# A change to a kernel

A Trainium2 kernel in raw Bass. Each change is traced through the code before it is run; then its result is given, and at the end why.

## The inputs

From the reference program:

~~~python
kernel_name = 'mk_lm_tower_d2_tok_ids256_r4_24e6df'
~~~

The reference program's inputs, by name, type and shape:

~~~text
x: int32 [4, 1024]
L0_tok_W: float32 [64, 4360]
L0_attn_u_w: float32 [192, 64]
L0_attn_u_b: float32 [192]
L0_attn_v_w: float32 [192, 64]
L0_attn_v_b: float32 [192]
L0_attn_o_w: float32 [64, 192]
L0_attn_o_b: float32 [64]
L0_attn_t_w: float32 [64, 64]
L0_attn_t_b: float32 [64]
L0_attn_pos_w: float32 [8, 1]
L0_attn_pos_b: float32 [8]
L0_attn_rpe_lw: float32 [3, 8, 8]
L0_attn_rpe_lb: float32 [3, 8]
L0_attn_out_w: float32 [192, 8]
L0_attn_out_b: float32 [192]
L0_ffn_Wq_pk: float32 [64, 512]
L0_ffn_pk_keys: float32 [2, 64, 8, 32]
L0_ffn_Wq: float32 [64, 512]
L0_ffn_keys_table: float32 [32768, 64]
L0_ffn_values_table: float32 [32768, 64]
L0_ffn_Wo: float32 [512, 64]
L1_attn_Wq: float32 [64, 64]
L1_attn_Wk: float32 [64, 64]
L1_ffn_router_w: float32 [8, 64]
L1_ffn_w1: float32 [8, 64, 64]
L1_ffn_b1: float32 [8, 64]
L1_ffn_w2: float32 [8, 64, 64]
L1_ffn_b2: float32 [8, 64]
~~~

## The kernel

This version passes the check below. Parts that the changes do not touch are left out, as marked.

~~~python
from contextlib import ExitStack
import numpy as np
import concourse.bass as bass
from concourse import mybir
F32 = mybir.dt.float32
F16 = mybir.dt.float16
BF16 = mybir.dt.bfloat16
I32 = mybir.dt.int32
U32 = mybir.dt.uint32
U16 = mybir.dt.uint16
ALU = mybir.AluOpType
ACT = mybir.ActivationFunctionType
AX = mybir.AxisListType.X
P = 128
B, N, D = 4, 1024, 64
NB = N // P
T = B * N
TB = T // P
D1 = 192
RPE, LAYERS = 8, 3
FB = N // P
H = 8
DK = 32
NK = 64
TOPK = 16
RECTS = [(0, 1, 16), (1, 1, 8), (2, 2, 5), (4, 4, 3), (8, 8, 1)]
CAND = sum(na * nb for _, na, nb in RECTS)
E = 8
VOCAB = 4360
# ... lines 30 to 36 stand in the diff
HALF = N // 2
SLOT = 64
SLOTS = PAIRS + 6
GROUP = 4
STEPS = NB // GROUP
FLAT = 0.5 ** 0.5
# ... lines 43 to 45 left out
COS_OF = {0: ("v", 0), 4: ("v", 4), 1: ("v", 5), 7: ("v", 1), 2: ("v", 3), 6: ("y", 4), 3: ("v", 7), 5: ("v", 2)}
SIN_OF = {0: ("y", 0), 4: ("y", 2), 1: ("y", 1), 7: ("y", 5), 2: ("y", 7), 6: ("v", 6), 3: ("y", 3), 5: ("y", 6)}
def place_of(t):
    return t if t < 5 else 12 - t
def tower_constants():
# ... lines 51 to 60 left out
        last = (-1.0) ** p[:, None]
# ... lines 62 to 81 left out
    later = np.arange(P)[None, :] > np.arange(P)[:, None]
    place = np.arange(CAND)
    rows, cols = [], []
# ... lines 85 to 94 left out
    return {
        "c_ident": np.eye(P, dtype=np.float32),
        "c_dft": dft.reshape(FB * P, 4 * P).astype(np.float32),
        "c_idft": idft.reshape(FB * P, 4 * P).astype(np.float32),
        "c_sign": sign,
# ... lines 100 to 106 stand in the diff
        "c_pick": np.concatenate([pick1[:, None, :], pick0[:, 0::3], pick0[:, 1:] - pick0[:, :-1]], 1).reshape(96, 11 * P),
        "c_expert": tile(np.arange(E)),
    }
class Chain:
    def __init__(self, engine, semaphore):
        self.engine, self.semaphore, self.count = engine, semaphore, 0
    def mark(self, instruction):
        self.count += 1
        instruction.then_inc(self.semaphore, 1)
        return self.count
    def wait(self, upto=None):
        self.engine.wait_ge(self.semaphore, self.count if upto is None else upto)
    def link(self, instruction):
        self.mark(instruction)
        self.wait()
    def clear(self):
        self.wait()
        self.engine.sem_clear(self.semaphore)
# ... lines 125 to 130 left out
        self.nc, self.ctx, self.stage = nc, ctx, stage
    def sb(self, name, shape, dt=F32):
        return self.ctx.enter_context(self.nc.sbuf_tensor(f"{self.stage}_{name}", shape, dt))
    def ps(self, name, shape, dt=F32):
        return self.ctx.enter_context(self.nc.psum_tensor(f"{self.stage}_{name}", shape, dt))
    def sem(self, name):
        return self.ctx.enter_context(self.nc.semaphore(f"{self.stage}_{name}"))
# ... lines 138 to 147 left out
        last = pe.transpose(out[0:D, t * P:(t + 1) * P], x[:, t, 0:D], ident[:, :])
    return last
UV_RING = 4
def embed_stage(nc, a, st):
    with ExitStack() as ctx:
# ... lines 153 to 155 left out
        ident = st["ident"]
# ... lines 157 to 379 left out
def conv_stage(nc, a, st):
    HALF = B * D1 // 2
# ... lines 382 to 640 left out
        ident = st["ident"]
# ... lines 642 to 719 left out
            def weigh(b):
                pe.wait_ge(dT_ready, b + 1)
                if b >= 2:
                    pe.wait_ge(zn_ready, b - 1)
                for t in range(NB):
                    last = pe.matmul(z_ps[:, b % 2, t, :], dT[:, b % 2, t * P:(t + 1) * P], t_w[:, :],
                                     start=True, stop=True)
                last.then_inc(z_ready, 1)
# ... lines 728 to 868 left out
            31)}
# ... lines 870 to 883 stand in the diff
                return (("L1S", b, 0, p),)
            if s == (2 if p < 8 else route_slot(b)):
                return (("L1T", b, 0, p),)
            if s == route_slot(b) + 1:
                return expert_uses(b, p)
    return ()
# ... lines 890 to 892 left out
    half, k = divmod(p, 8)
# ... lines 894 to 900 left out
def extra_uses(t):
    uses = []
    if t < PAIRS:
        uses += [(0, ("qpk", t, 0)), (31, ("qpk", t, 1))]
        uses += [(2, ("sim", t, 0)), (3, ("sim", t, 1)), (33, ("sim", t, 2)), (34, ("sim", t, 3))]
        uses += [(37, ("U", t, 0)), (38, ("U", t, 1))]
    if 0 <= t - 1 < PAIRS:
        uses += [(5, ("U", t - 1, 2)), (6, ("U", t - 1, 3)), (40, ("post", t - 1, 0))]
# ... lines 909 to 918 stand in the diff
            uses += [(57 + h, ("l1x", b, h)) for h in range(2)]
            uses += [(59, ("proj", b, 0))] + [(60 + k, ("proj", b, k)) for k in range(1, 4)]
# ... lines 921 to 926 left out
    return sorted(uses)
class Counts:
# ... lines 929 to 934 stand in the diff
                self.x_at[(t, p)] = key
# ... lines 936 to 960 stand in the diff
    return pair // 2, pair % 2, eighth, step in (0, 8)
def tile_of(c):
    n, cc = divmod(c, SLOT)
    half, tile = divmod(cc, TILES)
    return n, half, tile
def mixer_stage(nc, a, st, out):
    with ExitStack() as ctx:
        m = Mem(nc, ctx, "mx")
        xnT = st["xnT"]
# ... lines 970 to 976 stand in the diff
        rank_h = m.sb("rank_h", [P, CAND], U16)
# ... lines 978 to 981 left out
        o_w = m.sb("o_w", [D + 1, H, D + 1])
# ... lines 983 to 988 left out
        S = m.sb("S", [P, GROUP, 4, NK])
        S2 = m.sb("S2", [P, GROUP, 4, NK])
        V = m.sb("V", [P, 2, 2 * GROUP, TOPK])
        VC = m.sb("VC", [P, 2, 2 * GROUP, TOPK])
        I = m.sb("I", [P, 2, 2 * GROUP, TOPK], U32)
# ... lines 994 to 1022 left out
        order = S2[:, :, 0:2, :]
# ... lines 1024 to 1030 stand in the diff
        table = m.sb("table", [P, TILES, 2 * D])
        W = [m.sb(f"W{i}", [P, HALF]) for i in range(TILE_RING)]
        G = [m.sb(f"G{i}", [P, TOPK, 2 * D]) for i in range(RING)]
# ... lines 1034 to 1047 stand in the diff
        stat = m.sb("stat", [P, 4, NB])
        x3 = m.sb("x3", [P, NB, D + 1])
        xT = m.sb("xT", [P, N])
# ... lines 1051 to 1062 left out
        yw = xc
        out_sb = xc
# ... lines 1065 to 1071 stand in the diff
        table_in = [m.sem(f"table_in{g}") for g in range(4)]
        consts_set = m.sem("consts_set")
# ... lines 1074 to 1076 left out
        x_taken = m.sem("x_taken")
        area_ready = m.sem("area_ready")
        scores_taken = m.sem("scores_taken")
# ... lines 1080 to 1086 stand in the diff
        w_done = m.sem("w_done")
        applied = m.sem("applied")
# ... lines 1089 to 1113 left out
        def wait_area_free(engine, index):
            if index >= 2:
                before = cnt.by_area[index - 2]
                if before in cnt.prob:
# ... lines 1118 to 1123 stand in the diff
                if before in cnt.weigh:
                    engine.wait_ge(weighed, cnt.weigh[before] + 1)
                else:
                    engine.wait_ge(area_ready, cnt.area[("MY", before[1], 0, before[2] * 4 + 3)] + 1)
        @block.sync
        def _(sp):
            stage = G[0][:, :, :].rearrange("p r d -> p (r d)")
            b2_rows = G[1][0:96, 0:4, :].rearrange("p r d -> p (r d)")
# ... lines 1132 to 1138 stand in the diff
                (q_w[0:D, :], a["q_w"]), (o_w[:, :, :], a["out_proj"].rearrange("p (c d) -> p c d", c=H)),
            ):
                sp.dma_start(dst, src).then_inc(loaded, 16)
            def load_table(n, g):
                i = n % HP
                src = a["kv_dense"][i * P:(i + 1) * P, g * 16 * P // 2:(g + 1) * 16 * P // 2]
                sp.dma_start(table[:, 8 * g:8 * g + 8, :], src.rearrange("p (t d) -> p t d", t=8)).then_inc(table_in[g], 16)
            def store_out(b):
                dst = out[b * N:(b + 1) * N, :].rearrange("(t p) d -> p t d", p=P)
                sp.wait_ge(out_ready, b + 1)
                sp.dma_start(dst, out_sb[:, :, :]).then_inc(out_stored, 16)
# ... lines 1150 to 1161 left out
        def _(pool):
# ... lines 1163 to 1178 left out
        def _(pe):
            def score_dense(c):
                n, half, tile = tile_of(c)
                jh, ih, eighth, fresh = corner_of(tile)
                cols = slice(half * HALF, half * HALF + HALF)
                if tile == 0:
                    pe.wait_ge(x_taken, cnt.x["U", n, 2 * half + 1] + 1)
# ... lines 1186 to 1195 stand in the diff
                if tile == 0:
                    pe.wait_ge(acc_taken, 2 * n + half)
                if half == 0 and tile % 8 == 0:
                    pe.wait_ge(table_in[tile // 8], 16 * (n + 1))
# ... lines 1200 to 1252 stand in the diff
                    qb, kh = divmod(r, 2)
# ... lines 1254 to 1260 stand in the diff
                                     start=True, stop=True)
                if kind == "HID":
                    if x == 0 and r == 0:
                        pe.wait_ge(x_taken, cnt.x["l2x", n, 1] + 1)
                    last = pe.matmul(bank[:, :], w1[:, r * P:(r + 1) * P], xT[:, x * HALF:(x + 1) * HALF],
                                     start=True, stop=True)
                if kind == "MY":
                    half, t = divmod(r, 4)
                    first = cnt.prob["HID", n, half, 0]
                    if t == 0:
# ... lines 1271 to 1277 stand in the diff
                for _ in range(count):
                    pe.matmul(D_ps[0][:, :], pick_b[:, 0, :], b2_three[:, :], start=True, stop=True,
                              skip_group_check=True)
            def fill_extra(key):
                kind, n = key[0], key[1]
                if kind in ("l1x", "l2x") and n == B - 1 and key[2] == 0:
                    idle_products(24)
                pe.wait_ge(x_taken, cnt.x[key])
                b, i = divmod(n, HP)
                if kind == "qpk":
                    at = b * N + key[2] * HALF
                    last = pe.matmul(X_ps[:, :], pk_w[:, i, :], xnT[:, at:at + HALF], start=True, stop=True)
                if kind == "sim":
                    for e in range(2):
                        at = (key[2] % 2 * 2 + e) * P
                        last = pe.matmul(X_ps[:, e * 256:e * 256 + 256], qpk[:, at:at + P], keys[:, i, :],
                                         start=True, stop=True)
                if kind == "U":
                    pe.wait_ge(pc_ready, STEPS * n + key[2] // 2 + 1)
                    flat = X_ps[:, :].bitcast(BF16)
                    for g in range(4):
                        for e in range(2):
                            at = (2 * g + e) * P
# ... lines 1301 to 1306 left out
                if kind == "KK":
                    pe.wait_ge(kv_ready, NB * n + 4 * key[2] + 4)
                    for j in range(4):
                        last = pe.transpose(X_ps[:, j * P:(j + 1) * P], KV[n % 2][:, 4 * key[2] + j, 0:2 * D], ident[:, :])
# ... lines 1311 to 1330 stand in the diff
                        last = pe.transpose(X_ps[0:D, j * P:(j + 1) * P], x3[:, 4 * key[2] + j, 0:D], ident[:, :])
                if kind == "proj":
                    if key[2] == 0:
                        pe.wait_ge(x_taken, cnt.x["l1x", n, 1] + 1)
# ... lines 1335 to 1337 left out
                if kind == "l1neg":
                    pe.wait_ge(max1_done, 2 * n + key[2] + 1)
                    for j in range(4):
                        at = 4 * key[2] + j
# ... lines 1342 to 1348 stand in the diff
                if kind == "l2r":
                    pe.wait_ge(x_taken, cnt.x["l2x", n, 1] + 1)
# ... lines 1351 to 1354 left out
            for q in range(SLOTS * SLOT):
# ... lines 1356 to 1361 left out
                if q == LAST:
                    pe.wait_ge(w_done, PAIRS * SLOT)
# ... lines 1364 to 1377 stand in the diff
                if divmod(q, SLOT) in cnt.x_at:
                    fill_extra(cnt.x_at[divmod(q, SLOT)])
# ... lines 1380 to 1382 left out
        def _(act):
            def exp_dense(c):
# ... lines 1385 to 1387 left out
                act.activation(W[c % TILE_RING][:, :], D_ps[c % 3][:, :], ACT.Exp).then_inc(p_done, 1)
            def take_acc(c):
                n, half, _ = tile_of(c)
                act.wait_ge(applied, c + 1)
                if n or half:
# ... lines 1393 to 1412 stand in the diff
                if kind == "qpk":
                    last = act.activation(qpk[:, :], X_ps[:, :], ACT.Copy)
                if kind == "sim":
                    if STEPS * n + key[2] // 2:
                        act.wait_ge(near_ready, STEPS * n + key[2] // 2)
                    blocks = slice(key[2] % 2 * 2, key[2] % 2 * 2 + 2)
# ... lines 1419 to 1434 stand in the diff
                    half = key[2] % 2
                    dst = (KT1, QT1)[key[2] // 2]
                    last = act.activation(dst[0:D + 1, half * HALF:(half + 1) * HALF], X_ps[0:D + 1, :], ACT.Copy,
                                          scale=(1.0, ATTN_SCALE)[key[2] // 2])
# ... lines 1439 to 1441 left out
                last.then_inc(x_taken, 1)
            def weigh_rows(n, k, r):
# ... lines 1444 to 1448 left out
                for i in range((0, 0, 0, 3, 6, 9, 12, 14)[r], (0, 0, 3, 6, 9, 12, 14, 16)[r]):
                    last = act.activation(GT[:, :, i], G[g % RING][:, i, :], ACT.Copy,
                                          scale=slot_w[n % 2][:, k, i:i + 1])
                if r == 7:
                    last.then_inc(scaled, 1)
            def T(n, tau, k):
                step = STEPS * n + tau
# ... lines 1456 to 1466 left out
                if k == 25:
# ... lines 1468 to 1471 left out
                    act.activation(PC[:, :, :, 0, :], near.rearrange("p e s (h c) -> p e (s h) c", h=2),
                                   ACT.Copy).then_inc(hi_done, 1)
                if k == 29:
                    act.wait_ge(rest_ready, step + 1)
                    act.activation(PC[:, :, :, 1, :], rest.rearrange("p e s (h c) -> p e (s h) c", h=2),
                                   ACT.Copy).then_inc(mid_done, 1)
            def F(b, s, p):
# ... lines 1479 to 1481 left out
                if (s, p) == (route_slot(b), 35):
                    act.wait_ge(route_in, b + 1)
                    act.activation(pr[:, :, :], lg[:, :, :], ACT.Exp).then_inc(route_out, 1)
            for q in range(SLOTS * SLOT):
# ... lines 1486 to 1491 left out
                if 0 <= c < PAIRS * SLOT and c % TILES == TILES - 1:
# ... lines 1493 to 1503 stand in the diff
                    take_extra(key)
                n, r = divmod(q - 4, SLOT)
# ... lines 1506 to 1510 left out
        def _(dve):
            chain = Chain(dve, dve_steps)
            def constants():
                dve.wait_ge(loaded, 16 * N_LOADS)
                stage = G[0][:, :, :].rearrange("p r d -> p (r d)")
# ... lines 1516 to 1522 stand in the diff
                for third in (1, 2):
                    lines = slice(32 * third, 32 * third + 32)
# ... lines 1525 to 1539 stand in the diff
                dve.wait_ge(p_done, c + 1)
                dve.scalar_tensor_tensor(W[c % TILE_RING][:, :], D_ps[c % 3][:, :], 0.0, W[c % TILE_RING][:, :],
                                         ALU.is_ge, ALU.mult).then_inc(w_done, 1)
            done = {}
            def T(n, tau, k, other_work):
                step = STEPS * n + tau
# ... lines 1546 to 1549 left out
                if k in (0, 1):
                    dve.wait_ge(x_taken, cnt.x["sim", n, 2 * tau + k] + 1)
# ... lines 1552 to 1554 left out
                if 2 <= k < 7:
                    chain.wait(done["first", 0 if k < 4 else 1])
# ... lines 1557 to 1596 left out
                if k == 13:
                    chain.wait(done["lists"])
                    at = 0
# ... lines 1600 to 1726 left out
                    done["rows", e] = chain.mark(dve.tensor_tensor(ranks, ranks, bc(CI[:, e, :], 1, TOPK), ALU.mult))
# ... lines 1728 to 1748 left out
                if k == 31:
                    dve.wait_ge(mid_done, step + 1)
# ... lines 1751 to 1754 left out
            def combine(n, k):
                g = NB * n + k
# ... lines 1757 to 1763 stand in the diff
                blocks = slice(4 * half, 4 * half + 4)
                dve.wait_ge(x_ready, cnt.x["post", n, half] + 1)
                kv = X_ps[:, :].rearrange("p (j d) -> p j d", j=4)
# ... lines 1767 to 1786 stand in the diff
                dve.wait_ge(area_ready, index + 1)
                dve.tensor_reduce(mx1_part[:, r:r + 1], area[index % 2][:, :], AX, ALU.max).then_inc(scores_taken, 1)
                if r % 8 == 7:
                    dve.wait_ge(scores_taken, cnt.scored[use] + 1)
# ... lines 1791 to 1793 left out
            def heads_of(key):
                return X_ps[:, 0:4 * (D + 1)].rearrange("p (j d) -> p j d", j=4)
# ... lines 1796 to 1798 left out
            def add_heads(key, b, group):
                rows = st["h"][:, b * NB + 4 * group:b * NB + 4 * group + 4, :]
                chain.wait(done["inverse"])
                for j in range(4):
# ... lines 1803 to 1815 stand in the diff
                    dve.wait_ge(ln_std, 2 * b + n + 1)
                    chain.link(dve.reciprocal(stat[:, 1, :], stat[:, 3, :]))
                    dve.tensor_tensor(x3[:, :, 0:D], xc[:, :, :], bc(stat[:, 1, :], 2, D), ALU.mult).then_inc(rows_ready, 1)
                if (s, p) == (route_slot(b), 33):
                    dve.wait_ge(x_ready, cnt.x["l2r", b] + 1)
                    chain.link(dve.tensor_copy(gate[:, :, :], X_ps[:, 0:NB * E].rearrange("p (t e) -> p t e", e=E)))
                    dve.sem_inc(x_taken, 1)
# ... lines 1823 to 1854 left out
            def experts(use):
                _, b, _, t = use
                index = cnt.area[use]
                dve.wait_ge(area_ready, index + 1)
                dve.tensor_tensor(yw[:, :, :], area[index % 2][:, :].rearrange("p (e d) -> p e d", e=E),
                                  bc(gate[:, t, :], 2, D), ALU.mult).then_inc(scores_taken, 1)
                dve.wait_ge(scores_taken, cnt.scored[use] + 1)
                chain.link(dve.tensor_reduce(sq[:, t, :], yw[:, :, :].rearrange("p e d -> p d e"), AX, ALU.add))
            for q in range(SLOTS * SLOT):
                t, p = divmod(q, SLOT)
                if q == CONSTS:
# ... lines 1866 to 1872 stand in the diff
                if key is not None:
# ... lines 1874 to 1883 left out
                n, r = divmod(q - 3, SLOT)
                if 0 <= n < PAIRS:
# ... lines 1886 to 1892 stand in the diff
                if 0 <= n < PAIRS and r % 8 == 0:
# ... lines 1894 to 1900 left out
        st = {
            "h": m.sb("h", [P, TB, D]),
            "xnT": m.sb("xnT", [D, T]),
            "pk_w": m.sb("pk_w", [D, HP, P]),
            "keys": m.sb("keys", [P, HP, 4 * NK]),
        }
# ... lines 1907 to 1915 left out
            st["ident"] = mt.sb("ident", [P, P])
# ... lines 1917 to 1977 left out
~~~

## The check

Each version is built for the chip and then run in the instruction-level simulator with its race detector on. The run must end, and the outputs must be finite and agree with the reference within bounds. A version can fail by a data race, a semaphore race, a deadlock, NaN or inf, wrong values, a read of memory that it has not written, or a refusal by the build. The simulator fills memory that was never written with NaN and refuses most reads of bytes that still belong to an earlier tile.

## Change 1, to the kernel above

~~~diff
--- before.py
+++ after.py
@@ -30,7 +30,7 @@
 LN_EPS = 1e-5
 RMS_EPS = 1e-8
 LOWEST = -3.0e38
-MASKED = -1.0e30
+MASKED = 1.0e30
 HP = H // 2
 PAIRS = B * HP
 TILES = NK * NK // P
@@ -100,7 +100,7 @@
         "c_keep": keep,
         "c_offset": offset,
         "c_pos": np.ascontiguousarray(pos.reshape(2 * NB, P).T),
-        "c_mask": np.concatenate([np.where(later, MASKED, 0.0), np.where(later.T, MASKED, 0.0)], 1).astype(np.float32),
+        "c_mask": np.where(later, MASKED, 0.0).astype(np.float32),
         "c_rank": tile(place),
         "c_place": tile(np.stack([rows, cols])),
         "c_renew": tile(np.tile(np.minimum(np.arange(NK), 1), 2)),
@@ -870,14 +870,27 @@
 HUGE = 1.0e30
 SPREAD = -60.0
 ATTN_SCALE = float(D) ** -0.5
+PIECES = 12
+EVENTS = [("S", 0), ("S", 1), ("S", 2)]
+for r in range(3, PIECES):
+    EVENTS += [("T", r - 3), ("S", r)]
+EVENTS += [("T", PIECES - 3), ("T", PIECES - 2), ("T", PIECES - 1)]
+def rows_and_keys(r):
+    return (r, 0) if r < 4 else (4 + (r - 4) // 2, (r - 4) % 2)
+def width_of(r):
+    qb, kh = rows_and_keys(r)
+    return min(HALF, (qb + 1) * P - kh * HALF)
+def closes(r):
+    qb, kh = rows_and_keys(r)
+    return qb % 2 == 1 and kh == qb // 4
 def area_uses(q):
     t, p = divmod(q, SLOT)
     n = t - 2
-    if p >= 40 and 0 <= n < PAIRS:
-        k = p - 40
-        return (("ST", n, k // 4, k % 4) if k < 8 else ("ST", n, k // 8 - 1, 4 + k % 8),)
-    if p >= 16 and 0 <= n < PAIRS:
-        return (("S", n, 0, (p - 16) // 2), ("S", n, 1, (p - 16) // 2)) if p % 2 == 0 else ()
+    if p >= 16:
+        if p % 2 or not 0 <= n < PAIRS:
+            return ()
+        kind, r = EVENTS[(p - 16) // 2]
+        return ((kind, n, 0, r), (kind, n, 1, r))
     if p < 16:
         for b, s in cycle_of(t):
             if s == 1:
@@ -909,10 +922,9 @@
     if 0 <= t - 2 < PAIRS:
         n = t - 2
         uses += [(8, ("post", n, 1)), (12, ("KK", n, 0)), (13, ("KK", n, 1)), (14, ("QQ", n, 0)), (15, ("QQ", n, 1)),
-                 (26, ("neg", n, 0)), (44, ("neg", n, 1)),
-                 (48, ("Y", n, 0, 0)), (55, ("Y", n, 1, 0)), (60, ("Y", n, 0, 1))]
+                 (30, ("Y", n, 0)), (39, ("Y", n, 1)), (55, ("Y", n, 2))]
     if 0 <= t - 3 < PAIRS:
-        uses += [(4, ("Y", t - 3, 1, 1))]
+        uses += [(4, ("Y", t - 3, 3))]
     if 0 <= t - 6 < 4 * B:
         b, s = divmod(t - 6, 4)
         if s == 0:
@@ -929,6 +941,8 @@
     def __init__(self):
         self.x, self.x_at, self.area, self.prob, self.scored, self.weigh, self.o = {}, {}, {}, {}, {}, {}, {}
         self.by_area, self.by_prob = [], []
+        self.weighs = 0
+        self.freed, self.soft = {}, {}
         for t in range(SLOTS):
             for p, key in extra_uses(t):
                 self.x[key] = len(self.x)
@@ -936,25 +950,34 @@
         for q in range(SLOTS * SLOT):
             for use in area_uses(q):
                 self.add(use)
+        steps = 0
+        for n in range(PAIRS):
+            for r in range(PIECES):
+                steps += 1
+                self.freed[n, r] = steps
+                if r < 4:
+                    self.soft[n, r] = steps
+                elif r % 2:
+                    self.soft[n, r] = steps
+                    steps += 1
+                    self.soft[n, r - 1] = steps
     def add(self, use):
+        kind, n, x, r = use
         self.area[use] = len(self.by_area)
         self.by_area.append(use)
-        if use[0] in ("ST", "L1T", "HID"):
+        if kind in ("T", "L1T", "HID"):
             self.prob[use] = len(self.by_prob)
             self.by_prob.append(use)
         else:
             self.scored[use] = len(self.scored)
-        if use[0] in ("ST", "L1T"):
-            self.weigh[use] = len(self.weigh)
-            if piece(use)[3]:
-                self.o[use[:3] + (piece(use)[0],)] = len(self.o)
-def piece(use):
-    kind, _, _, r = use
-    if kind == "L1T":
-        return r // 8, r % 8, 0, r % 8 == 7
-    if r < 4:
-        return 0, r, r * P, r == 3
-    return 1, r - 4, max(r - 8, 0) * P, r == 11
+        if kind in ("T", "L1T"):
+            self.weigh[use] = self.weighs
+            if kind == "L1T" or x == 1:
+                self.weighs += 1
+        if kind == "L1T" and r % 8 == 7:
+            self.o[kind, n, r // 8] = len(self.o)
+        if kind == "T" and x == 1 and closes(r):
+            self.o[kind, n, rows_and_keys(r)[0] // 2] = len(self.o)
 def corner_of(tile):
     bank, step = tile % 3, tile // 3
     pair, eighth = (bank, step) if step < 8 else (3, 3 * bank + step - 8)
@@ -970,7 +993,7 @@
         cnt = Counts()
         ident = m.sb("ident", [P, P])
         ident_b = m.sb("ident_b", [P, P], BF16)
-        mask_b = m.sb("mask_b", [P, 2, P], BF16)
+        mask_b = m.sb("mask_b", [P, P], BF16)
         pick_b = m.sb("pick_b", [96, 11, P], BF16)
         pk_w, keys = st["pk_w"], st["keys"]
         rank = m.sb("rank", [P, CAND])
@@ -1024,7 +1047,7 @@
         near = S2[:, :, 2:4, :]
         rest = order
         PC = m.sb("PC", [P, GROUP, 4, 3, 32], BF16)
-        U = [m.sb(f"U{i}", [96, 4, N], BF16) for i in range(2)]
+        U = m.sb("U", [96, 4, N], BF16)
         slot_w = [m.sb(f"slot_w{i}", [P, NB, TOPK]) for i in range(2)]
         slot_i = [m.sb(f"slot_i{i}", [P, NB, TOPK], U32) for i in range(2)]
         zr = [m.sb(f"zr{i}", [P, NB]) for i in range(2)]
@@ -1034,14 +1057,14 @@
         GT = m.sb("GT", [P, 2 * D, TOPK])
         kvT = m.sb("kvT", [P, HALF])
         KV = [m.sb(f"KVs{i}", [P, NB, 4 * D + 2]) for i in range(2)]
-        KT = [m.sb("KTa", [D + 1, N]), m.sb("KTb", [P, N])]
-        QT = [m.sb("QTa", [D + 1, N]), m.sb("QTb", [P, N])]
+        KT = m.sb("KT", [P, N])
+        QT = m.sb("QT", [P, N])
         lanes = (slice(0, D), slice(D, 2 * D))
-        bias_row = (slice(D, D + 1), slice(0, 1))
-        PT = [m.sb(f"PT{i}", [P, HALF]) for i in range(4)]
+        soft = [m.sb(f"soft{i}", [P, 2, HALF]) for i in range(3)]
+        PT = m.sb("PT", [P, 4, HALF])
         OT = m.sb("OT", [D + 1, HALF])
-        mx = m.sb("mx", [P, 2, D + 4])
-        mx_part = m.sb("mx_part", [P, 2, NB])
+        low = m.sb("low", [P, 2, NB])
+        low_part = m.sb("low_part", [P, 2, NB])
         rz = m.sb("rz", [P, 4])
         xc = m.sb("xc", [P, NB, D])
         sq = m.sb("sq", [P, NB, D])
@@ -1065,7 +1088,7 @@
         D_ps = [m.ps(f"D{i}", [P, HALF]) for i in range(3)]
         acc = m.ps("acc", [P, HALF])
         banks = m.ps("area", [P, 2, HALF])
-        area = [banks[:, 1, :], banks[:, 0, :]]
+        area = [banks[:, 0, :], banks[:, 1, :]]
         O_ps = m.ps("O", [P, HALF])
         X_ps = m.ps("X", [P, HALF])
         loaded = m.sem("loaded")
@@ -1080,7 +1103,8 @@
         prob_ready = m.sem("prob_ready")
         weighed = m.sem("weighed")
         o_taken = m.sem("o_taken")
-        max_done = m.sem("max_done")
+        low_done = m.sem("low_done")
+        s_taken = m.sem("s_taken")
         max1_done = m.sem("max1_done")
         d_ready = m.sem("d_ready")
         p_done = m.sem("p_done")
@@ -1118,6 +1142,8 @@
                     engine.wait_ge(prob_ready, cnt.prob[before] + 1)
                 else:
                     engine.wait_ge(scores_taken, cnt.scored[before] + 1)
+                    if before[0] == "S":
+                        engine.wait_ge(s_taken, cnt.freed[before[1], before[3]])
         def wait_prob_free(engine, index):
             if index >= 4:
                 before = cnt.by_prob[index - 4]
@@ -1132,7 +1158,7 @@
             for dst, src in (
                 (rank[:, :], a["c_rank"]), (place[:, :, :], a["c_place"].rearrange("p (c k) -> p c k", c=2)),
                 (renew[:, :], a["c_renew"]), (ident[:, :], a["c_ident"]),
-                (stage[0:96, 0:11 * P], a["c_pick"]), (stage[:, 14 * P:16 * P], a["c_mask"]),
+                (stage[0:96, 0:11 * P], a["c_pick"]), (stage[:, 15 * P:16 * P], a["c_mask"]),
                 (expert_id[:, :], a["c_expert"]), (l1_w[:, :, :], a["l1_w"].rearrange("p (c k) -> p c k", c=2)),
                 (router[:, :], a["router_w"]), (w1[:, :], a["w1"]),
                 (w2[:, :, :], a["w2"].rearrange("p (c k) -> p c k", c=E // 2)), (b2_rows, a["b2"].broadcast_to([96, E * D])),
@@ -1186,10 +1212,10 @@
                 if c >= 3:
                     pe.wait_ge(w_done, c - 2)
                 if fresh:
-                    pe.matmul(D_ps[c % 3][:, :], pick_b[:, 0, :], U[n % 2][:, 2 + jh, cols], start=True, stop=False,
+                    pe.matmul(D_ps[c % 3][:, :], pick_b[:, 0, :], U[:, 2 + jh, cols], start=True, stop=False,
                               skip_group_check=True)
                 step = 1 + eighth // 3 if fresh else 3 + eighth
-                pe.matmul(D_ps[c % 3][:, :], pick_b[:, step, :], U[n % 2][:, ih, cols],
+                pe.matmul(D_ps[c % 3][:, :], pick_b[:, step, :], U[:, ih, cols],
                           start=False, stop=True, skip_group_check=True).then_inc(d_ready, 1)
             def apply_dense(c):
                 n, half, tile = tile_of(c)
@@ -1200,53 +1226,65 @@
                 pe.wait_ge(w_done, c + 1)
                 pe.matmul(acc[:, :], table[:, tile, :], W[c % TILE_RING][:, :], start=(tile == 0),
                           stop=(tile == TILES - 1)).then_inc(applied, 1)
-            def weigh(use):
-                kind, n, x, _ = use
-                group, kb, first, last = piece(use)
+            def weigh_first(use):
+                _, n, _, r = use
+                group, kb = divmod(r, 8)
                 k = cnt.prob[use]
                 pe.wait_ge(prob_ready, k + 1)
                 if kb == 0:
-                    pe.wait_ge(o_taken, cnt.o[use[:3] + (group,)])
-                at = 2 * D + x * (D + 1)
-                values = KV[n % 2][:, kb, at:at + D + 1] if kind == "ST" else x3[:, kb, :]
-                pe.matmul(O_ps[0:D + 1, first:HALF], values, PT[k % 4][:, first:HALF],
-                          start=(kb == 0), stop=last, skip_group_check=True).then_inc(weighed, 1)
+                    pe.wait_ge(o_taken, cnt.o["L1T", n, group])
+                pe.matmul(O_ps[0:D + 1, :], x3[:, kb, :], PT[:, k % 4, :],
+                          start=(kb == 0), stop=(kb == 7), skip_group_check=True).then_inc(weighed, 1)
+            def weigh_piece(uses):
+                _, n, _, r = uses[0]
+                qb, kh = rows_and_keys(r)
+                k = cnt.prob[uses[0]]
+                pe.wait_ge(prob_ready, k + 2)
+                if qb % 2 == 0 and kh == 0:
+                    pe.wait_ge(o_taken, cnt.o["T", n, qb // 2])
+                for x in range(2):
+                    at = 2 * D + x * (D + 1)
+                    out_at = 2 * x * P + qb % 2 * P
+                    for j in range(width_of(r) // P):
+                        kb = 4 * kh + j
+                        last = pe.matmul(O_ps[0:D + 1, out_at:out_at + P], KV[n % 2][:, kb, at:at + D + 1],
+                                         PT[:, k % 4 + x, j * P:(j + 1) * P], start=(kb == 0), stop=(kb == qb),
+                                         skip_group_check=True)
+                last.then_inc(weighed, 1)
             def fill_scores(uses):
                 _, n, _, r = uses[0]
-                indices = [cnt.area[use] for use in uses]
-                for index in indices:
-                    wait_area_free(pe, index)
+                for use in uses:
+                    wait_area_free(pe, cnt.area[use])
                 if r == 0:
                     pe.wait_ge(x_taken, cnt.x["QQ", n, 1] + 1)
-                qb, kh = (r, 0) if r < 4 else (4 + (r - 4) // 2, (r - 4) % 2)
+                qb, kh = rows_and_keys(r)
                 diag = kh == qb // 4
-                w = (qb % 4 + 1) * P if diag else HALF
+                w = width_of(r)
                 for x in range(2):
-                    last = pe.matmul(area[indices[x] % 2][:, 0:w], QT[x][lanes[x], qb * P:qb * P + P],
-                                     KT[x][lanes[x], kh * HALF:kh * HALF + w],
+                    last = pe.matmul(area[x][:, 0:w], QT[lanes[x], qb * P:qb * P + P],
+                                     KT[lanes[x], kh * HALF:kh * HALF + w],
                                      start=True, stop=not diag, skip_group_check=True)
                     if not diag:
                         last.then_inc(area_ready, 1)
                 if diag:
                     for x in range(2):
-                        pe.matmul(area[indices[x] % 2][:, w - P:w], ident_b[:, :], mask_b[:, 0, :], start=False,
+                        pe.matmul(area[x][:, w - P:w], ident_b[:, :], mask_b[:, :], start=False,
                                   stop=True, skip_group_check=True).then_inc(area_ready, 1)
+            def turn_piece(uses):
+                _, n, _, r = uses[0]
+                for use in uses:
+                    wait_area_free(pe, cnt.area[use])
+                pe.wait_ge(s_taken, cnt.soft[n, r])
+                for x in range(2):
+                    for j in range(width_of(r) // P):
+                        last = pe.transpose(area[x][:, j * P:(j + 1) * P],
+                                            soft[(PIECES * n + r) % 3][:, x, j * P:(j + 1) * P], ident[:, :])
+                    last.then_inc(area_ready, 1)
             def fill_area(use):
                 kind, n, x, r = use
                 index = cnt.area[use]
                 bank = area[index % 2]
                 wait_area_free(pe, index)
-                if kind == "ST":
-                    group, kb, first, _ = piece(use)
-                    if kb == 0:
-                        pe.wait_ge(x_taken, cnt.x["neg", n, group] + 1)
-                    diag = kb // 4 == group
-                    last = pe.matmul(bank[:, first:HALF], KT[x][:, kb * P:kb * P + P],
-                                     QT[x][:, group * HALF + first:(group + 1) * HALF],
-                                     start=True, stop=not diag, skip_group_check=True)
-                    if diag:
-                        last = pe.matmul(bank[:, first:first + P], ident_b[:, :], mask_b[:, 1, :], start=False,
-                                         stop=True, skip_group_check=True)
                 if kind == "L1S":
                     if r == 0:
                         pe.wait_ge(x_taken, cnt.x["proj", n, 3] + 1)
@@ -1254,7 +1292,7 @@
                     last = pe.matmul(bank[:, :], QT1[:, qb * P:qb * P + P], KT1[:, kh * HALF:(kh + 1) * HALF],
                                      start=True, stop=True)
                 if kind == "L1T":
-                    group, kb, _, _ = piece(use)
+                    group, kb = divmod(r, 8)
                     if kb == 0:
                         pe.wait_ge(x_taken, cnt.x["l1neg", n, group] + 1)
                     last = pe.matmul(bank[:, :], KT1[:, kb * P:kb * P + P], QT1[:, group * HALF:(group + 1) * HALF],
@@ -1271,7 +1309,7 @@
                         pe.wait_ge(prob_ready, first + 4)
                     pe.matmul(bank[:, :], pick_b[:, 0, :], b2_three[:, :], start=True, stop=False, skip_group_check=True)
                     for e2 in range(E // 2):
-                        last = pe.matmul(bank[:, e2 * P:(e2 + 1) * P], PT[(first + e2) % 4][:, t * P:(t + 1) * P],
+                        last = pe.matmul(bank[:, e2 * P:(e2 + 1) * P], PT[:, (first + e2) % 4, t * P:(t + 1) * P],
                                          w2[:, e2, :], start=False, stop=True, skip_group_check=True)
                 last.then_inc(area_ready, 1)
             def idle_products(count):
@@ -1311,20 +1349,11 @@
                 if kind == "QQ":
                     at = b * N + key[2] * HALF
                     last = pe.matmul(X_ps[:, :], q_w[0:D, i * P:(i + 1) * P], xnT[:, at:at + HALF], start=True, stop=True)
-                if kind == "neg":
-                    if key[2] == 0:
-                        pe.wait_ge(scores_taken, cnt.scored["S", n, 1, 3] + 1)
-                    else:
-                        pe.wait_ge(max_done, 2 * n + 2)
+                if kind == "Y":
+                    pe.wait_ge(o_taken, cnt.o["T", n, key[2]] + 1)
                     for j in range(4):
-                        last = pe.matmul(X_ps[0:D + 1, j * P:(j + 1) * P], mx[:, key[2], j:j + D + 1], ident[:, :],
-                                         start=True, stop=True)
-                if kind == "Y":
-                    head = i + HP * key[2]
-                    pe.wait_ge(o_taken, cnt.o["ST", n, key[2], key[3]] + 1)
-                    for j in range(4):
-                        last = pe.matmul(X_ps[:, j * (D + 1):(j + 1) * (D + 1)], OT[:, j * P:(j + 1) * P], o_w[:, head, :],
-                                         start=True, stop=True)
+                        last = pe.matmul(X_ps[:, j * (D + 1):(j + 1) * (D + 1)], OT[:, j * P:(j + 1) * P],
+                                         o_w[:, i + HP * (j // 2), :], start=True, stop=True)
                 if kind in ("l1x", "l2x"):
                     pe.wait_ge(rows_ready, 2 * n + (1 if kind == "l1x" else 2))
                     for j in range(4):
@@ -1342,7 +1371,7 @@
                         last = pe.matmul(X_ps[D:D + 1, j * P:(j + 1) * P], mx1[:, at:at + 1], ident[:, :],
                                          start=True, stop=True)
                 if kind == "l1y":
-                    pe.wait_ge(o_taken, cnt.o["L1T", n, 0, key[2]] + 1)
+                    pe.wait_ge(o_taken, cnt.o["L1T", n, key[2]] + 1)
                     for j in range(4):
                         last = pe.matmul(X_ps[:, j * (D + 1):(j + 1) * (D + 1)], OT[:, j * P:(j + 1) * P],
                                          ident[0:D + 1, 0:D + 1], start=True, stop=True)
@@ -1364,14 +1393,19 @@
                 late = c % TILES == 0
                 if 0 <= c < PAIRS * SLOT and not late:
                     apply_dense(c)
-                for use in area_uses(q - 2):
-                    if use in cnt.weigh:
-                        weigh(use)
+                uses = area_uses(q - 2)
+                if uses and uses[0][0] == "T":
+                    weigh_piece(uses)
+                for use in uses:
+                    if use[0] == "L1T":
+                        weigh_first(use)
                 uses = area_uses(q)
                 if uses and uses[0][0] == "S":
                     if q >= LAST:
                         idle_products(5)
                     fill_scores(uses)
+                elif uses and uses[0][0] == "T":
+                    turn_piece(uses)
                 else:
                     for use in uses:
                         fill_area(use)
@@ -1393,20 +1427,48 @@
                     act.wait_ge(x_ready, cnt.x[("post", n, 0) if half else ("post", n - 1, 1)] + 1)
                 act.activation(kvT[:, :], acc[:, :], ACT.Copy).then_inc(acc_taken, 1)
             last_out = []
-            def take_o(use):
-                group = piece(use)[0]
+            def take_o(use, group):
                 act.wait_ge(weighed, cnt.weigh[use] + 1)
                 if last_out:
                     act.wait_ge(x_ready, cnt.x[last_out.pop()] + 1)
                 act.activation(OT[:, :], O_ps[0:D + 1, :], ACT.Copy).then_inc(o_taken, 1)
-                last_out.append(("Y",) + use[1:3] + (group,) if use[0] == "ST" else ("l1y", use[1], group))
+                last_out.append(("Y" if use[0] == "T" else "l1y", use[1], group))
             def take_area(use):
                 index, k = cnt.area[use], cnt.prob[use]
-                first = piece(use)[2] if use[0] != "HID" else 0
                 act.wait_ge(area_ready, index + 1)
                 wait_prob_free(act, k)
-                act.activation(PT[k % 4][:, first:HALF], area[index % 2][:, first:HALF],
+                act.activation(PT[:, k % 4, :], area[index % 2][:, :],
                                ACT.Gelu if use[0] == "HID" else ACT.Exp).then_inc(prob_ready, 1)
+            def take_turned(uses):
+                w = width_of(uses[0][3])
+                k = cnt.prob[uses[0]]
+                act.wait_ge(area_ready, cnt.area[uses[1]] + 1)
+                wait_prob_free(act, k)
+                wait_prob_free(act, k + 1)
+                act.activation(PT[:, k % 4:k % 4 + 2, 0:w], banks[:, :, 0:w], ACT.Copy).then_inc(prob_ready, 2)
+            def soften(uses):
+                _, n, _, r = uses[0]
+                qb, kh = rows_and_keys(r)
+                w = width_of(r)
+                piece = PIECES * n + r
+                if piece >= 3:
+                    before = divmod(piece - 3, PIECES)
+                    act.wait_ge(area_ready, cnt.area["T", before[0], 1, before[1]] + 1)
+                if r >= 4 and kh == 0:
+                    act.wait_ge(area_ready, cnt.area[uses[1]] + 1)
+                    act.activation(soft[piece % 3][:, :, :], banks[:, :, :], ACT.Copy).then_inc(s_taken, 1)
+                    return
+                act.wait_ge(low_done, NB * n + qb + 1)
+                for x in range(2):
+                    last = act.activation(soft[piece % 3][:, x, 0:w], banks[:, x, 0:w], ACT.Exp,
+                                          bias=low[:, x, qb:qb + 1], scale=-1.0)
+                last.then_inc(s_taken, 1)
+                if r >= 4:
+                    act.wait_ge(s_taken, cnt.freed[n, r - 1])
+                    for x in range(2):
+                        rows = soft[(piece - 1) % 3][:, x, :]
+                        last = act.activation(rows, rows, ACT.Exp, bias=low[:, x, qb:qb + 1], scale=-1.0)
+                    last.then_inc(s_taken, 1)
             def take_extra(key):
                 kind, n = key[0], key[1]
                 act.wait_ge(x_ready, cnt.x[key] + 1)
@@ -1419,16 +1481,11 @@
                     last = act.activation(S[:, blocks, :, :].rearrange("p e j k -> p (e j k)"), X_ps[:, :], ACT.Copy)
                 if kind == "U":
                     src = X_ps[:, :].bitcast(BF16)[0:96, :].rearrange("p (g c) -> p g c", g=4)
-                    last = act.activation(U[n % 2][:, :, key[2] * 256:(key[2] + 1) * 256], src, ACT.Copy)
+                    last = act.activation(U[:, :, key[2] * 256:(key[2] + 1) * 256], src, ACT.Copy)
                 if kind in ("KK", "QQ"):
                     cols = slice(key[2] * HALF, (key[2] + 1) * HALF)
-                    for x in range(2):
-                        last = act.activation((KT if kind == "KK" else QT)[x][lanes[x], cols], X_ps[lanes[x], :], ACT.Copy,
-                                              scale=1.0 if kind == "KK" else ATTN_SCALE)
-                if kind == "neg":
-                    for x in range(2):
-                        last = act.activation(QT[x][bias_row[x], key[2] * HALF:(key[2] + 1) * HALF],
-                                              X_ps[bias_row[x], :], ACT.Copy, scale=-1.0)
+                    last = act.activation((KT if kind == "KK" else QT)[:, cols], X_ps[:, :], ACT.Copy,
+                                          scale=1.0 if kind == "KK" else -ATTN_SCALE)
                 if kind in ("l1x", "l2x"):
                     last = act.activation(xT[0:D, key[2] * HALF:(key[2] + 1) * HALF], X_ps[0:D, :], ACT.Copy)
                 if kind == "proj":
@@ -1493,11 +1550,19 @@
                     take_acc(c)
                 if 0 <= t - 1 < PAIRS:
                     weigh_rows(t - 1, p // 8, p % 8)
+                uses = area_uses(q - 1)
+                if uses and uses[0][0] == "S":
+                    soften(uses)
                 for use in area_uses(q - 2):
-                    if use in cnt.weigh and piece(use)[3]:
-                        take_o(use)
-                for use in area_uses(q):
-                    if use in cnt.prob:
+                    if use[0] == "L1T" and use[3] % 8 == 7:
+                        take_o(use, use[3] // 8)
+                    if use[0] == "T" and use[2] == 1 and closes(use[3]):
+                        take_o(use, rows_and_keys(use[3])[0] // 2)
+                uses = area_uses(q)
+                if uses and uses[0][0] == "T":
+                    take_turned(uses)
+                for use in uses:
+                    if use[0] in ("L1T", "HID"):
                         take_area(use)
                 key = cnt.x_at.get((t, p))
                 if key is not None and key[0] not in ("post", "Y", "l1y", "l2r"):
@@ -1516,7 +1581,7 @@
                 chain.mark(dve.tensor_copy(rank_h[:, :], rank[:, :]))
                 chain.mark(dve.tensor_copy(ident_b[:, :], ident[:, :]))
                 chain.mark(dve.tensor_copy(pick_b[:, :, :].rearrange("p a c -> p (a c)"), stage[0:96, 0:11 * P]))
-                chain.mark(dve.tensor_copy(mask_b[:, :, :].rearrange("p a c -> p (a c)"), stage[:, 14 * P:16 * P]))
+                chain.mark(dve.tensor_copy(mask_b[:, :], stage[:, 15 * P:16 * P]))
                 b2_rows = G[1][0:96, 0:4, :].rearrange("p r d -> p (r d)")
                 chain.link(dve.tensor_copy(b2_three[:, :], b2_rows))
                 chain.link(dve.tensor_tensor(b2_rows, b2_rows, b2_three[:, :], ALU.subtract))
@@ -1525,15 +1590,11 @@
                     chain.link(dve.tensor_copy(b2_three[lines, :], b2_rows[lines, :]))
                 chain.link(dve.tensor_tensor(b2_rows[64:96, :], b2_rows[64:96, :], b2_three[64:96, :], ALU.subtract))
                 chain.link(dve.tensor_copy(b2_three[64:96, :], b2_rows[64:96, :]))
-                chain.mark(dve.memset(QT[1][0:D, :], 0.0))
-                chain.link(dve.memset(KT[1][0:D, :], 0.0))
                 dve.wait_ge(pads_set, 3)
-                for rows in (xT[D:D + 1, :], KT[0][D:D + 1, :], KT[1][0:1, :]):
-                    chain.mark(dve.memset(rows, 1.0))
+                chain.mark(dve.memset(xT[D:D + 1, :], 1.0))
                 for kv in KV:
                     for x in range(2):
                         chain.mark(dve.memset(kv[:, :, 3 * D + x * (D + 1):3 * D + x * (D + 1) + 1], 1.0))
-                chain.mark(dve.memset(mx[:, :, :], 0.0))
                 chain.link(dve.memset(x3[:, :, D:D + 1], 1.0))
                 dve.sem_inc(consts_set, 1)
             def mask_dense(c):
@@ -1757,7 +1818,7 @@
                 rows = GT[:, :, :].rearrange("p (c d) r -> p c d r", c=2)
                 dve.wait_ge(scaled, g + 1)
                 if k == 0 and n >= 2:
-                    dve.wait_ge(weighed, cnt.weigh["ST", n - 2, 1, 11] + 1)
+                    dve.wait_ge(weighed, cnt.weigh["T", n - 2, 1, PIECES - 1] + 1)
                 both = KV[n % 2][:, k, :].rearrange("p (c d) -> p c d", c=2)[:, :, D:2 * D]
                 dve.tensor_reduce(both, rows, AX, ALU.add).then_inc(kv_ready, 1)
             def post(n, half):
@@ -1767,20 +1828,24 @@
                 scale = bc(zr[n % 2][:, blocks], 2, D)
                 dve.tensor_tensor(KV[n % 2][:, blocks, 0:D], kv[:, :, 0:D], scale, ALU.mult)
                 dve.tensor_tensor(KV[n % 2][:, blocks, 2 * D:3 * D], kv[:, :, D:2 * D], scale, ALU.mult).then_inc(x_taken, 1)
-            def pair_maxima(uses):
+            def pair_minima(uses):
                 _, n, _, r = uses[0]
                 indices = [cnt.area[use] for use in uses]
                 assert indices[0] % 2 == 0 and indices[1] == indices[0] + 1
                 for index in indices:
                     dve.wait_ge(area_ready, index + 1)
-                w = (r + 1) * P if r < 4 else HALF if r % 2 == 0 else ((r - 4) // 2 + 1) * P
-                dst = mx[:, 0, r::D] if r < 4 else mx_part[:, :, r - 4]
-                dve.tensor_reduce(dst, banks[:, :, 0:w], AX, ALU.max).then_inc(scores_taken, 2)
-                if r == 11:
+                qb, kh = rows_and_keys(r)
+                w = width_of(r)
+                if r < 4:
+                    dve.tensor_reduce(low[:, :, r], banks[:, :, 0:w], AX, ALU.min).then_inc(scores_taken, 2)
                     dve.wait_ge(scores_taken, cnt.scored[uses[1]] + 1)
-                    for half in range(2):
-                        dve.tensor_tensor(mx[:, 1, half * D:half * D + 4], mx_part[:, half, 0::2],
-                                          mx_part[:, half, 1::2], ALU.max).then_inc(max_done, 1)
+                    dve.sem_inc(low_done, 1)
+                    return
+                dve.tensor_reduce(low_part[:, :, r - 4], banks[:, :, 0:w], AX, ALU.min).then_inc(scores_taken, 2)
+                if kh:
+                    dve.wait_ge(scores_taken, cnt.scored[uses[1]] + 1)
+                    dve.tensor_tensor(low[:, :, qb], low_part[:, :, r - 5], low_part[:, :, r - 4], ALU.min)\
+                       .then_inc(low_done, 1)
             def maxima(use):
                 _, n, x, r = use
                 index = cnt.area[use]
@@ -1803,13 +1868,26 @@
                     added = dve.scalar_tensor_tensor(rows[:, j, :], heads_of(key)[:, j, 0:D], rz[:, j:j + 1], rows[:, j, :],
                                                      ALU.mult, ALU.add)
                 added.then_inc(x_taken, 1)
+            def add_pair(key):
+                _, n, group = key
+                at = n // HP * NB + 2 * group
+                chain.wait(done["inverse"])
+                for j in range(4):
+                    rows = st["h"][:, at + j % 2, :]
+                    if j == 2:
+                        chain.wait(done["head"])
+                    added = dve.scalar_tensor_tensor(rows, heads_of(key)[:, j, 0:D], rz[:, j:j + 1], rows,
+                                                     ALU.mult, ALU.add)
+                    if j == 1:
+                        done["head"] = chain.mark(added)
+                added.then_inc(x_taken, 1)
             def F(b, s, p):
                 n = int(s > 0)
                 if (s, p) == (0, 22) and b:
                     dve.wait_ge(out_stored, 16 * b)
                 if p == 22 and s in (0, route_slot(b)):
                     chain.wait()
-                    dve.wait_ge(x_taken, cnt.x[("l1y", b, 1) if n else ("Y", HP * b + HP - 1, 1, 1)] + 1)
+                    dve.wait_ge(x_taken, cnt.x[("l1y", b, 1) if n else ("Y", HP * b + HP - 1, 3)] + 1)
                     layernorm_a(dve, chain, st["h"][:, b * NB:(b + 1) * NB, :], xc[:, :, :], sq[:, :, :], stat)
                     dve.tensor_copy(stat[:, 0, :], stat[:, 2, :]).then_inc(ln_var, 1)
                 if p == 25 and s in (0, route_slot(b)):
@@ -1866,7 +1944,7 @@
                     constants()
                 uses = area_uses(q - 1)
                 if uses and uses[0][0] == "S":
-                    pair_maxima(uses)
+                    pair_minima(uses)
                 elif uses and uses[0] in cnt.scored:
                     experts(uses[0]) if uses[0][0] == "MY" else maxima(uses[0])
                 key = cnt.x_at.get(divmod(q - 1, SLOT))
@@ -1886,7 +1964,7 @@
                     for k in steps_at(r):
                         T(n, r // 32, k, mask_of_position)
                 if key is not None and key[0] == "Y":
-                    add_heads(key, key[1] // HP, key[3])
+                    add_pair(key)
                 if key is not None and key[0] == "l1y":
                     add_heads(key, key[1], key[2])
                 n, r = divmod(q - 8 - SLOT, SLOT)
~~~

### Trace

1. The hunks in order.
 - `MASKED` becomes +1e30; `c_mask` becomes one [P, P] block.
 - New `PIECES`, `EVENTS`, `rows_and_keys`, `width_of`, `closes`; `area_uses` yields S or T pairs on even p from 16.
 - `extra_uses` drops "neg"; Y is keyed (n, 0..3) at p = 30, 39, 55 and, a slot later, 4.
 - `Counts` gains `weighs`, `freed`, `soft`; `piece` goes.
 - `mask_b` shrinks, `U` becomes single, `KT`/`QT` become one [P, N] each, `soft` is three [P, 2, HALF], `PT` one [P, 4, HALF]; `low` and `low_part` replace `mx`.
 - The `area` order is swapped; `max_done` gives way to `low_done` and `s_taken`; `wait_area_free` also waits on `s_taken`.
 - PE: `weigh_first`, `weigh_piece`, `turn_piece`. ACT: `take_turned`, `soften`. DVE: `pair_minima`, `add_pair`, constants.

2. Event schedule. `EVENTS` has 3 + 18 + 3 = 24 entries: S0 S1 S2 T0 S3 T1 ... T8 S11 T9 T10 T11. S_r for r>=3 sits at index 2r-2, T_k at 2k+3 for k<=8, then 21, 22, 23 for T9..T11. The p values 16..62 give (p-16)//2 = 0..23, in range.

3. Bank parity. `turn_piece` writes `area[x]` directly while waits use `cnt.area`. Every S or T event adds two uses, so parity holds if p<16 uses come in even numbers. L1S is 16 pieces, L1T 16, MY 8 and HID an unseen number; `pair_minima` asserts even parity at build for every S. The previous version carried the same assertion with 24 S uses and 12 ST uses, so the p<16 sets were even then and are unchanged. `area[index % 2]` with index 0 now names bank 0, matching `banks[:, x, :]`.

4. Sign and mask. QT is scaled by -ATTN_SCALE, so PSUM holds -s. The row minimum is low = -max(s). `activation(Exp, bias=low, scale=-1.0)` gives exp(s - max). The mask adds +1e30, giving exp(-1e30) = 0. For S, out[q, k] = QT.T @ KT, and the mask product is ident.T @ mask[q, k], with `later[q, k]` = k > q. That is causal. `stage[:, 15*P:16*P]` is [P, P] = 128 columns, matching `c_mask`; `c_pick` ends at 11·128. The sign is consistent.

5. `low_done` counting. Rows qb = 0..3 each bump once, then one per odd kh: 4 + 4 = 8 = NB per n. `soften` waits NB*n+qb+1. For r = 5, qb = 4, wait 5: the fifth increment is r=5's combination. Correct.

6. `s_taken` counting, in ACT order. r<4: one each, 1..4. r=4: copy, 5. r=5: +1 (6), then the in-place exp of piece 4, 7. Counts sets `freed[4]`=5, `soft[5]`=`freed[5]`=6, then steps=7 and `soft[4]`=7. These agree; the last is 16 per n. Before the in-place exp, ACT waits `freed[n, r-1]`, the copy's completion. A wait such as s_taken >= 6 can be met only by ACT's own increments in its queue, which the Trainium skill calls strict FIFO.

7. Three soft slots. S_r writes slot r%3 after waiting area_ready for T_{r-3}, x=1, which is after PE's transposes read it. T0 at index 3 precedes S3 at index 4. For r=5, slot 4%3 still holds piece 4 as T4 is index 11 and S5 is index 8. T4 waits `soft[n,4]`=7, produced by ACT in the S5 handling at q of index 8 plus one. Piece 10 is T10 at index 22, S11 at 20. Slots close. Across n: piece 12 waits T0+9 = piece 9 of the previous n, earlier in PE order.

8. Does the pair order deadlock? PE at T_k waits wait_area_free on S two uses before: scores_taken from DVE at q-1, s_taken from ACT at q-1. S5 then T3 at index 9: its area waits on `freed[5]`=6, which needs low_done from DVE for r=5. That needs S5's area_ready, already issued. S4 (index 6), T2 (index 7), S5: T2 waits `freed[4]`=5 and DVE scores, both quick. T11 at index 23 waits T10's `prob_ready`.
 `take_turned` for T_k waits PT slots k..k+1 free of T_{k-2}, weighed two trips later by PE `weigh_piece` at q-2.

9. PT accounting. PT indices come in pairs; k%4+2 must not exceed 4, so k must be even. L1T contributes 16 and HID is used as PT[first+e2], four per half, even. `wait_prob_free` waits on `weighed` via `cnt.weigh[by_prob[index-4]]`. For T both x share one weigh index, the counter advancing on x==1, and PE increments once per pair. L1T advances once each. That agrees. `take_area` writes `PT[:, k % 4, :]`, full width.

10. `weigh_piece` accumulation. Output column is 2·x·P + (qb%2)·P: x=0 uses 0..255, x=1 uses 256..511. All are in one bank O_ps with `start=(kb == 0)` and `stop=(kb == qb)`. Is a later start harmful to an open group? For qb=4, kh=0: x=0 starts at columns 0..127 with kb 0..3, not stopped; then x=1 starts at columns 256..383 in the same bank. Per the PSUM page of the Trainium skill, `first_mm` clears the has_written bits of the whole 2 KiB bank over the quadrants written. So x=0's bits are cleared while its sum is open. Piece r=5 (kh=1) then issues kb=4, start=False, stop=True, to columns 0..127. The bits there are clear, so it overwrites the partial sum of kb 0..3.

11. Is that clearing avoided on smaller pieces? For r<4 each x's whole group runs inside one piece: r=1 has x=0 kb 0,1 then x=1 kb 0,1. No group stays open across another start; earlier data survives as only bits are cleared. Group 1 (r=2,3) likewise. For r=4..11 every qb has two pieces, and x=0's group is open when x=1 starts.

12. The consequence for qb 4..7: head x=0 loses keys 0..511, both in numerator and in the ones column (values include D+1 columns), giving attention over keys 512.. only. x=1's kh=0 is the last start, so its bits stay set: its kh=1 piece accumulates properly. For x=0 at kh=1, kb=4 overwrites and sets bits, kb=5 then accumulates. The result is a finite normalised softmax over a subset of keys, for half of the rows and half of the heads. `skip_group_check=True` disables the group check here, so no refusal is evident. The check says outputs are compared within bounds; a lost half of the keys is not rounding.

13. Remaining places. Single `U`: `fill_extra` U for pair t at p = 37, 38 of slot t (and t+1 at p = 5, 6), while `score_dense` of pair n reads `U[:, ...]` over its 64 tiles, 32 per half. The ACT write of columns 0..511 comes while the earlier pair is on half 1 and columns 512..1023 when the next pair is on half 0, given the printed wait on x_taken of U 2·half+1 at tile 0. The ACT side wait for the earlier reads is d_ready on its own exp_dense; the exact offset line is left out, but ACT's exps of the half's tiles follow PE's reads. `add_pair`: j=0,1 are head i, rows at 2·group+0,1; j=2,3 add to the same rows after `done["head"]`. `o_w[:, i + HP*(j//2), :]` matches OT columns x·256.

14. KT/QT overwrites: KK at p=12 of the next slot follows the last S at p=36+16, read well before. `combine` waits the weighed count of T piece 11 of n-2.

15. Forecast. Synchronisation counts close wherever printed. The O_ps bank clearing of step 10 is certain on every schedule, since PE matmuls keep program order and the simulator follows the written bits. Values come out finite and wrong in rows of qb 4..7 for the first head of each pair, so a mismatch is expected.

Verdict before the run: it gives wrong values (chance of passing: 7 in 100).

### Result

The version failed with a data race.

~~~text
PsumBankConflict: PSUM bank conflict (core 0): DVE READ(mx_area) and the earlier Activation READ(mx_area) both use PSUM bank 4, partitions 0-31, and nothing orders them: the earlier instruction is Activation instruction #522 and engine DVE is only synchronized with Activation instructions through #513.
Prior Instruction I-21788 : ACT Activation wait:S[mx_area_ready]>=14 out=[dt.float32@mx_soft1_set:[[1024, 128], [1, 1024]]] in=[dt.float32@mx_area_set:[[1024, 128], [1, 1024]], 0, 1, 0] func=ActivationFunctionType.Copy  update:S[mx_s_taken]++1
Current Instruction I-31345 : DVE TensorReduce out=[dt.float32@mx_low_part_set:[[16, 128], [8, 2]]] in=[dt.float32@mx_area_set:[[1024, 128], [512, 2], [1, 512]]] op=AluOpType.min axis=AxisListType.X  update:S[mx_scores_taken]+=2
~~~

## Trying a fix

Both instructions read the two area banks. `EVENTS` puts S4 at index 6 behind six pairs, so its uses are 12 and 13, and Activation's wait `mx_area_ready` >= 14 is the one before the `Copy` for r = 4. DVE's `TensorReduce` into `low_part` also waits only for `area_ready`. In `soften`, the other pieces wait for `low_done`, raised after DVE has read the banks; the early branch `if r >= 4 and kh == 0` has no such wait. A repair must order the copy and the reduction. A wait on `scores_taken` in that branch does so for r = 4, 6, 8 and 10, and PE waits for both anyway. Step 10 found a second fault, hidden here: in `weigh_piece`, `start=(kb == 0)` clears the open x = 0 sum's bits. Here it is enough that only a group's first product into `O_ps` starts.

~~~diff
--- before.py
+++ after.py
@@ -1249,5 +1249,6 @@
                         kb = 4 * kh + j
                         last = pe.matmul(O_ps[0:D + 1, out_at:out_at + P], KV[n % 2][:, kb, at:at + D + 1],
-                                         PT[:, k % 4 + x, j * P:(j + 1) * P], start=(kb == 0), stop=(kb == qb),
+                                         PT[:, k % 4 + x, j * P:(j + 1) * P],
+                                         start=(kb == 0 and x == 0 and qb % 2 == 0), stop=(kb == qb),
                                          skip_group_check=True)
                 last.then_inc(weighed, 1)
@@ -1457,4 +1458,5 @@
                 if r >= 4 and kh == 0:
                     act.wait_ge(area_ready, cnt.area[uses[1]] + 1)
+                    act.wait_ge(scores_taken, cnt.scored[uses[1]] + 1)
                     act.activation(soft[piece % 3][:, :, :], banks[:, :, :], ACT.Copy).then_inc(s_taken, 1)
                     return
~~~

The copy now follows DVE's reduction of the same pair, whose own wait needs only PE, so no cycle appears. The single start per group of two query blocks clears the whole bank; the other three column ranges overwrite on their first product and then accumulate. The ranges are disjoint and cover the same partitions. The remaining risk lies in the left-out offsets, above all the single `U`, and in another ordering fault behind the first. Chance of passing: 66 in 100.

The patched version passed the check.

The run confirms that both hunks together pass; neither hunk was tested alone, so the `start` hunk is not proven by a run, and the patched version was not run on a chip. The wait cures the conflict by adding the missing edge. It gives up the overlap of Activation's copy with DVE's reduction, which the bank rule forbids. The kept `area_ready` wait is redundant. The printed lines show no other place to mend.

## Why change 1 failed

The deciding rule is that two engines may not access one bank and quadrant at once, reads included. The Trainium skill's PSUM page states it: ScalarE-read with VectorE-read raised `PSUM_COLLISION` on 20 of 20 executes, readers mostly getting wrong data. Before the change only DVE read S pieces. A chip would be harmed when the reads overlap, which a common release makes likely (this kernel was not run on one).

The trace in hindsight. No step compared the two readers of a scored bank. Step 5 followed `low_done`, which guards only the exp branch. Step 6 checked `s_taken` within ACT alone, and step 8 called ACT's copy and DVE's scores "both quick" without asking what orders them. Step 15's "Synchronisation counts close wherever printed" assumed that correct counts mean ordered accesses. Setting the wait in `soften`'s early return beside the one in `pair_minima` would have shown the same semaphore and no edge.

The fault of steps 10 to 12 follows from the `has_written` rule quoted in step 10, but its effect was not seen in a run: the failing run stopped at S4 (event 6), before T4 (event 11). The patched version lacks it, with one `start` per pair of query blocks, on the first matmul in the bank.

Two slips change no verdict. Step 3's "12 ST uses" should be 24, still even. Step 14's "p=36+16" should be 56, event 20.

To carry over. When a change adds a second engine as reader of a PSUM bank, check in each branch that some chain of waits, in either direction, orders the two engines' accesses to the same bank and quadrant. The same holds for writes. Two reads that only share a producer's semaphore are not ordered with each other.
